# A change to a kernel

A Trainium2 kernel in Tile for eight cores. Each change is traced through the code before it is run; then its result is given, and at the end why.

## The inputs

From the reference program:

~~~python
kernel_name = 'mk_adaln_d1_jaxref_r8_cfa9b4'
~~~

The reference program's inputs, by name, type and shape, before any split over the cores:

~~~text
L0_attn_x: bfloat16 [16, 256, 128]
L0_attn_w_qkv: bfloat16 [128, 3072]
L0_attn_w_o: bfloat16 [1024, 128]
L0_attn_log_p: bfloat16 [16, 1, 1]
L0_attn_log_a: bfloat16 [16, 1, 1]
L0_attn_w1: bfloat16 [32, 32]
L0_attn_b1: bfloat16 [32]
L0_attn_w2: bfloat16 [32, 16]
L0_attn_b2: bfloat16 [16]
L0_ffn_gate_w: bfloat16 [8, 128]
L0_ffn_lb_bias: bfloat16 [8]
L0_ffn_expert_gate_w: bfloat16 [8, 64, 128]
L0_ffn_expert_up_w: bfloat16 [8, 64, 128]
L0_ffn_expert_down_w: bfloat16 [8, 128, 64]
L0_ffn_shared_gate_w: bfloat16 [128, 128]
L0_ffn_shared_up_w: bfloat16 [128, 128]
L0_ffn_shared_down_w: bfloat16 [128, 128]
L0_c: bfloat16 [16, 128]
L0_wmod: bfloat16 [128, 768]
~~~

## The kernel

This version passes the check below. Parts that the changes do not touch are left out, as marked.

~~~python
import ml_dtypes
import numpy as np
import concourse.bass as bass
from concourse import mybir
F32 = mybir.dt.float32
BF = mybir.dt.bfloat16
HF = mybir.dt.float16
A = mybir.ActivationFunctionType
OP = mybir.AluOpType
AX = mybir.AxisListType
PSUM = bass.MemoryType.PSUM
BIG = 1e30
def input_shard_spec():
    m = ("core_a", "core_b", "hbm")
    return {"L0_attn_x": (m, None, None), "L0_c": (m, None)}
def _tables():
    d = np.arange(64)
    inv = 1.0 / 10000.0 ** (np.arange(0, 64, 2, dtype=np.float32) / 64.0)
    ang = np.arange(256, dtype=np.float32)[None, :] * inv[d % 32][:, None].astype(np.float32)
    cos, sin = np.cos(ang), np.sin(ang)
    sin = np.where((d < 32)[:, None], -sin, sin)
    cos, sin = np.tile(cos, (2, 1)), np.tile(sin, (2, 1))
# ... lines 23 to 42 left out
def kernel(tc, ins, outs):
# ... lines 44 to 51 left out
    with (
        tc.tile_pool(name="one", bufs=1) as one,
        tc.tile_pool(name="two", bufs=2) as two,
        tc.tile_pool(name="dram", bufs=1, space=bass.MemoryType.DRAM) as dram,
        tc.tile_pool(name="pS", bufs=3, space=PSUM) as pS,
        tc.tile_pool(name="pH", bufs=3, space=PSUM) as pH,
        tc.tile_pool(name="pM", bufs=2, space=PSUM) as pM,
        tc.manual_schedule(engines={mybir.EngineType.Activation, mybir.EngineType.SP}),
    ):
        def misc(dt=F32, n=512):
            return pM.tile([128, n], dt, name="misc", tag="misc")
        def hbank():
            return pH.tile([128, 512], F32, name="hb", tag="hb")
        def sbank():
            return pS.tile([128, 512], F32, name="S", tag="S")
        nc.scalar.preload_act_table_set("natural_log_exp_and_others")
        xs = one.tile([128, 2, 2, 128], BF, name="xs")
        wqkv = one.tile([128, 3072], BF, name="wqkv")
        cT = one.tile([128, 2], BF, name="cT")
        wmod = one.tile([128, 768], BF, name="wmod")
        cbt = one.tile([128, cb_np.shape[1]], HF, name="cbt")
        cft = one.tile([128, cf_np.shape[1]], F32, name="cft")
        prm = one.tile([16, 3], BF, name="prm")
        w1a = one.tile([16, 32], BF, name="w1a")
        w1b = one.tile([16, 32], BF, name="w1b")
        w2 = one.tile([32, 16], BF, name="w2")
        b1t = one.tile([128, 32], BF, name="b1t")
        b1c = one.tile([32, 1], BF, name="b1c")
# ... lines 80 to 94 left out
        wo = one.tile([128, 8, 128], BF, name="wo")
        nc.sync.dma_start(out=b1c[:], in_=ins["L0_attn_b1"][:].unsqueeze(1))
        cgt = [one.tile([128, 259], F32, name=f"cg{i}", tag=f"T{15 - i}") for i in range(3)]
# ... lines 98 to 100 left out
        wg = one.tile([128, 5, 128], BF, name="wg")
        wu = one.tile([128, 5, 128], BF, name="wu")
        wd = one.tile([128, 8, 64], BF, name="wd")
        wds = one.tile([128, 128], BF, name="wds")
# ... lines 105 to 110 left out
        exn = one.tile([128, 1024], BF, name="exn")
        nc.gpsimd.memset(exn[:].bitcast(F32), 0.0)
        nc.sync.dma_start(out=exn[0:8, :], in_=exn_d[:, :])
        gw = one.tile([8, 128], BF, name="gw")
        nc.sync.dma_start(out=gw[:], in_=ins["L0_ffn_gate_w"][:, :])
        lb = one.tile([1, 8], BF, name="lb")
        nc.sync.dma_start(out=lb[:], in_=ins["L0_ffn_lb_bias"][:].unsqueeze(0))
        o = 0
        def cut(n):
            nonlocal o
            r = cbt[:, o:o + n]
            o += n
            return r
# ... lines 124 to 126 left out
        QZ = one.tile([128, 32, 4, 48], HF, name="QZ")
        QY = one.tile([128, 16, 8, 32], HF, name="QY")
        Kr = one.tile([128, 8, 2, 256], HF, name="Kr")
        Va = one.tile([128, 2, 2, 16, 65], HF, name="Va")
        NP = 3
        Pt = [one.tile([128, 2, 256], HF, name=f"Pt{i}") for i in range(NP)]
        identb = one.tile([128, 128], BF, name="identb")
        nc.vector.tensor_copy(identb[:], ident)
        eps = one.tile([128, 1], F32, name="eps")
        nc.vector.memset(eps[:], -0.5)
        def layernorm(src, dst, n, act=False):
            st = two.tile([128, n, 6], F32, name="st")
            mv = two.tile([128, n, 2], F32, name="mv")
# ... lines 140 to 143 left out
            ve = two.tile([128, n], F32, name="ve")
            nc.vector.tensor_scalar(ve[:], mv[:, :, 1], 1e-5, None, OP.add)
            rs = two.tile([128, n], F32, name="rs")
            if act:
                nc.scalar.activation(rs[:], ve[:], A.Ln)
                nc.scalar.activation(rs[:], rs[:], A.Exp, scale=-0.5)
            else:
                nc.gpsimd.tensor_tensor(rs[:], ve[:], eps[:, 0:1].broadcast_to([128, n]), OP.pow)
            for i in range(n):
                nc.vector.tensor_scalar(dst[:, i, :], src[:, i, :], mv[:, i, 0:1], rs[:, i:i + 1], OP.subtract, OP.mult)
        ec = one.tile([128, 2], F32, name="ec")
        nc.scalar.activation(ec[:], cT[:], A.Exp, scale=-1.0)
        nc.vector.tensor_scalar(ec[:], ec[:], 1.0, None, OP.add)
        nc.vector.reciprocal(ec[:], ec[:])
        sc = one.tile([128, 2], HF, name="sc")
        nc.vector.tensor_tensor(sc[:], ec[:], cT[:], OP.mult)
        xh = one.tile([128, 4, 128], HF, name="xh")
        layernorm(xs.rearrange("p b k h -> p (b k) h"), xh, 4, True)
        for q in range(4):
            nc.gpsimd.memset(QZ[:, 8 * q:8 * q + 8].bitcast(F32), 0.0)
        nc.gpsimd.memset(Va[:, :, :, :, 64:65], 1.0)
        for t in Pt:
            nc.gpsimd.memset(t[:].bitcast(F32), 0.0)
        for q in range(2):
            nc.gpsimd.memset(QY[:, 8 * q:8 * q + 8].bitcast(F32), 0.0)
        pm = misc()
        for i, ch in enumerate((0, 1, 3, 4)):
            nc.tensor.matmul(pm[:, 2 * i:2 * i + 2], wmod[:, ch * 128:ch * 128 + 128], sc[:], start=True, stop=True)
        modT = one.tile([128, 4, 2], F32, name="modT")
# ... lines 173 to 176 left out
        wsw = one.tile([128, 2048], BF, name="wsw")
# ... lines 178 to 182 left out
        hT = one.tile([128, 2, 2, 128], HF, name="hT")
        px = misc(HF, 1024)
        for i in range(4):
            nc.tensor.transpose(px[:, i * 128:i * 128 + 128], xh[:, i, :], ident)
# ... lines 187 to 189 left out
        KF = one.tile([128, 256], F32, name="KF")
        KT4 = one.tile([128, 260], HF, name="KT4")
        W1S = one.tile([128, 2, 32, 4], HF, name="W1S")
        W2S = one.tile([128, 2, 16, 8], HF, name="W2S")
        W1K = one.tile([128, 32, 4], HF, name="W1K")
        KG = one.tile([128, 259], F32, name="KG")
        NX = 3
        XK = [one.tile([128, 4, 2, 256], HF, name=f"XK{i}") for i in range(NX)]
        W1C = one.tile([128, 32, 4], HF, name="W1C")
        W2C = one.tile([128, 16, 4], HF, name="W2C")
        b1p = one.tile([128, 1], F32, name="b1p")
        pp2 = one.tile([128, 3], F32, name="pp2")
        npc2 = one.tile([128, 1], F32, name="npc2")
        l4b = two.tile([128, 259], F32, name="l4b", tag="t1", bufs=4)
        def tables():
            pw = misc()
            nc.tensor.matmul(pw[:, 0:32], e8[0:16, :], w1a[:], start=True, stop=True)
            nc.tensor.matmul(pw[0:64, 32:64], e4[0:16, 0:64], w1b[:], start=True, stop=True, skip_group_check=True)
# ... lines 208 to 215 left out
            nc.vector.tensor_tensor(
                W1K[0:64], pw[0:64, 32:64].unsqueeze(2).broadcast_to([64, 32, 4]),
                mask4[0:64].unsqueeze(1).broadcast_to([64, 32, 4]), OP.mult)
            pe = misc()
            nc.tensor.matmul(pe[:, 0:3], e8[0:16, :], prm[:], start=True, stop=True)
            nc.tensor.matmul(pe[0:64, 3:6], e4[0:16, 0:64], prm[:], start=True, stop=True, skip_group_check=True)
            pp = one.tile([128, 6], F32, name="pp")
# ... lines 223 to 227 left out
            sp = one.tile([128, 6], F32, name="sp")
            sp2 = one.tile([128, 3], F32, name="sp2")
            nc.vector.scalar_tensor_tensor(sp2[:], pp2[:], -1.0, pp2[:], OP.mult, OP.max)
            nc.scalar.activation(sp2[:], sp2[:], A.Exp, scale=-1.0)
            nc.scalar.activation(sp2[:], sp2[:], A.Ln, bias=1.0)
            nc.vector.scalar_tensor_tensor(sp2[:], pp2[:], 0.0, sp2[:], OP.max, OP.add)
            nc.vector.tensor_scalar(npc2[:], sp2[:, 0:1], -1.0, None, OP.mult)
            nc.vector.scalar_tensor_tensor(sp[:], pp[:], -1.0, pp[:], OP.mult, OP.max)
            nc.scalar.activation(sp[:], sp[:], A.Exp, scale=-1.0)
            nc.scalar.activation(sp[:], sp[:], A.Ln, bias=1.0)
            nc.vector.scalar_tensor_tensor(sp[:], pp[:], 0.0, sp[:], OP.max, OP.add)
            npc = one.tile([128, 6], F32, name="npc")
            nc.vector.tensor_scalar(npc[:], sp[:], -1.0, None, OP.mult)
            yield
            nc.scalar.activation(KF[:], dist8, A.Ln, scale=sp[:, 1:2], bias=1.0)
            nc.vector.tensor_scalar(KF[:], KF[:], npc[:, 0:1], pp[:, 2:3], OP.mult, OP.add)
            nc.vector.tensor_tensor(KF[:], KF[:], future, OP.add)
            l4 = one.tile([128, 260], F32, name="l4")
            nc.scalar.activation(l4[0:64, :], dist4[0:64, :], A.Ln, scale=sp[0:64, 4:5], bias=1.0)
            nc.gpsimd.tensor_tensor(cgt[1][:], cgt[1][:], pp2[:, 2:3].broadcast_to([128, 259]), OP.add)
            nc.scalar.activation(KG[:], cgt[0][:], A.Ln, scale=sp2[:, 1:2], bias=1.0)
            nc.scalar.activation(l4b[0:64, :], cgt[2][0:64, :], A.Ln, scale=sp2[0:64, 1:2], bias=1.0)
            nc.vector.memset(KT4[64:96, :], 1.0)
            nc.vector.tensor_scalar(KT4[0:64, :], l4[0:64, :], npc[0:64, 3:4], None, OP.mult)
            yield
            nc.scalar.activation(W1K[64:65], b1t[64:65].unsqueeze(2).broadcast_to([1, 32, 4]), A.Copy)
            yield
        def tables2():
            pw = misc()
            nc.tensor.matmul(pw[0:64, 0:32], e4[0:16, 0:64], w1b[:], start=True, stop=True, tile_position=(0, 0), skip_group_check=True)
            nc.tensor.matmul(pw[64:128, 0:32], e4[0:16, 0:64], w1a[:], start=True, stop=True, tile_position=(0, 64), skip_group_check=True)
            nc.tensor.matmul(pw[:, 64:80], f4[0:32, :], w2[:], start=True, stop=True, skip_group_check=True)
            nc.tensor.matmul(pw[:, 80:81], f4[0:32, :], b1c[:], start=True, stop=True, skip_group_check=True)
            pws = two.tile([128, 96], F32, name="pws", tag="t1", bufs=4)
            nc.scalar.activation(pws[:, 0:32], pw[:, 0:32], A.Copy)
            nc.scalar.activation(pws[:, 64:81], pw[:, 64:81], A.Copy)
            nc.gpsimd.tensor_tensor(
                W1C[:], pws[:, 0:32].unsqueeze(2).broadcast_to([128, 32, 4]),
                mask4.unsqueeze(1).broadcast_to([128, 32, 4]), OP.mult)
            nc.gpsimd.tensor_tensor(
                W2C[:], pws[:, 64:80].unsqueeze(2).broadcast_to([128, 16, 4]),
                mask4.unsqueeze(1).broadcast_to([128, 16, 4]), OP.mult)
            nc.gpsimd.tensor_copy(b1p[:], pws[:, 80:81])
            yield
            nc.scalar.activation(KG[:], KG[:], A.Copy, scale=npc2[:, 0:1])
            nc.gpsimd.tensor_tensor(KG[:], KG[:], cgt[1][:], OP.add)
            k4 = two.tile([128, 259], HF, name="k4", tag="t1", bufs=4)
            nc.scalar.activation(k4[0:64, :], l4b[0:64, :], A.Copy, scale=npc2[0:64, 0:1])
            yield
            for q in range(4):
                nc.gpsimd.tensor_copy(XK[0][0:64, q], k4[0:64, 3 - q:259 - q].unsqueeze(1).broadcast_to([64, 2, 256]))
            for t in XK[1:]:
                nc.sync.dma_start(out=t[0:64], in_=XK[0][0:64])
            yield
        def warm(rhs=wqkv[:, 0:512], bank=hbank):
            nc.tensor.matmul(bank()[:, 0:512], ident, rhs, start=True, stop=True)
        rl = []
        def rope(blk, pair, isk, bank, pool2):
            csh = (coskh if isk else cosqh)[:, blk * 128:blk * 128 + 128]
            sn = (sink if isk else sinq)[:, blk * 128:blk * 128 + 128]
            r = two.tile([128, 2, 2, 2, 128], HF, name="r", bufs=4)
            rl.append(r)
            t1 = two.tile([128, 2, 2, 128], HF, name="t1", tag="t1", bufs=4)
            t2 = two.tile([128, 2, 2, 128], HF, name="t2", bufs=3)
            for s in range(2):
                pq = bank()
                cc = (8 if isk else 0) + 2 * pair + s
                rhs = hT[:, blk].rearrange("p b t -> p (b t)")
                nc.tensor.matmul(pq[:, 0:256], wqkv[:, cc * 128:cc * 128 + 128], rhs, start=True, stop=True)
                nc.tensor.matmul(pq[:, 256:512], wsw[:, cc * 128:cc * 128 + 128], rhs, start=True, stop=True)
                nc.scalar.activation(r[:, s].rearrange("p q b t -> p (q b t)"), pq[:], A.Copy)
                yield
            nc.vector.tensor_tensor(t1[:], r[:, :, 0], csh.unsqueeze(1).unsqueeze(1).broadcast_to([128, 2, 2, 128]), OP.mult)
            e2 = nc.gpsimd if pool2 else nc.vector
            e2.tensor_tensor(t2[:], r[:, :, 1], sn.unsqueeze(1).unsqueeze(1).broadcast_to([128, 2, 2, 128]), OP.mult)
            if isk:
                nc.gpsimd.tensor_tensor(Kr[:, 2 * pair:2 * pair + 2, :, blk * 128:blk * 128 + 128], t1[:], t2[:], OP.add)
            else:
                for hh in range(2):
                    pr = slice(64 * hh, 64 * hh + 64)
                    w = 16 if blk else 8
                    if blk:
                        dst = QY[pr, :, 2 * pair:2 * pair + 2, 16 * hh:16 * hh + 16].rearrange("p n s i -> p s n i")
                    else:
                        dst = QZ[pr, :, pair, :].rearrange("p n (s c) -> p s n c", s=3)[:, 0:3:2, :, 8 * hh:8 * hh + 8]
                    nc.vector.tensor_tensor(dst, t1[pr].rearrange("p s b (g i) -> p s (b g) i", i=w),
                                            t2[pr].rearrange("p s b (g i) -> p s (b g) i", i=w), OP.add)
            yield
        def vproj(blk, eng):
            for b in range(2):
                for s in range(2):
                    pv = misc()
                    nc.tensor.matmul(pv[:], hT[:, blk, b, :], wqkv[:, 2048 + 512 * s:2560 + 512 * s], start=True, stop=True)
                    dst, src = Va[:, blk, b, 8 * s:8 * s + 8, 0:64], pv.rearrange("p (h d) -> p h d", d=64)
                    if eng == "act" or (eng == "mix" and b == 0):
                        nc.scalar.activation(dst, src, A.Copy)
                    else:
                        nc.vector.tensor_copy(dst, src)
                    yield
        Ts, Sb, Xb, Gb, mxs = {}, {}, {}, {}, {}
        def tslot(u):
            i = u % 16
            return one.tile([128, 2, 16 * (i // 2 + 9)], F32, name=f"Tu{i}", tag=f"T{i}")
        def unit_a(g, act):
            n = 8 * (g + 1)
            S = sbank()
# ... lines 334 to 341 left out
            X = two.tile([128, 1024], HF, name="X", bufs=2)
            if act:
                nc.scalar.activation(X[:, 0:2 * n], S[:, 0:2 * n], A.Copy)
            else:
                nc.vector.tensor_copy(X[:, 0:2 * n], S[:, 0:2 * n])
            Sb[g], Xb[g] = S, X
        def unit_b(g):
            n = 8 * (g + 1)
            X = Xb.pop(g)
            G = two.tile([128, 4, 512], HF, name="G", bufs=2)
            for hf in range(2):
                H = hbank()
                m0 = (252 if hf == 0 else 248) - 8 * g
                nc.tensor.matmul(H[:, 0:2 * n], W1K[0:65].rearrange("p c r -> p (c r)"),
                                 KT4[0:65, m0:m0 + n].unsqueeze(1).broadcast_to([65, 2, n]), start=True, stop=False)
                nc.tensor.matmul(H[:, 0:2 * n], W1S[:, hf].rearrange("p c r -> p (c r)"), X[:, 0:2 * n], start=False, stop=True)
                nc.scalar.activation(G[:, hf, 0:2 * n], H[:, 0:2 * n], A.Gelu)
            Gb[g] = G
        def unit_c(g):
            n = 8 * (g + 1)
            S, G = Sb.pop(g), Gb.pop(g)
# ... lines 363 to 365 left out
            T = tslot(g)[:, :, 0:n]
            mx = one.tile([128, 2], F32, name=f"mx{g}")
            for b in range(2):
                nc.vector.tensor_tensor_reduce(
                    T[:, b, :], S[:, b * n:b * n + n], KF[:, 248 - 8 * g:248 - 8 * g + n], -1.0, 3e38, OP.add, OP.min, mx[:, b:b + 1])
            nc.gpsimd.tensor_tensor(T, T, mx.unsqueeze(2).broadcast_to([128, 2, n]), OP.subtract)
            Ts[g] = T
        Dr = {}
        XRa = []
        def group_a(p, engines):
            n = 16 * (p + 1)
            X = two.tile([128, 1024], HF, name="X", bufs=2)[:, 0:4 * n].rearrange("p (k f) -> p k f", k=2)
            for kb in range(2):
                S = sbank()
# ... lines 380 to 385 left out
                if engines[kb] == "act":
                    nc.scalar.activation(X[:, kb], S[:, 0:2 * n], A.Copy)
                else:
                    with tc.high_priority(offset=200):
                        nc.vector.tensor_copy(X[:, kb], S[:, 0:2 * n])
            D = Dr[p] = dram.tile([16, 16, 2, n], HF, name=f"D{p}")
            nc.sync.dma_start(out=D[:].rearrange("(k h) i b n -> (h i) k (b n)", k=2), in_=X)
        def group_r(p):
            n = 16 * (p + 1)
            D = Dr.pop(p)
            if not XRa:
                XRa.append(one.tile([128, 2, 2, 512], HF, name="XRa", tag="wsw"))
            m0 = 240 - 16 * p
            nc.sync.dma_start(out=XK[p % NX][64:128].rearrange("p q b m -> p (q b) m")[:, :, m0:m0 + n],
                              in_=D[:].rearrange("h (r q) b n -> (h r) (q b) n", q=4))
            XR = XRa[0][:, p % 2, :, 0:2 * n]
            src = D[:].rearrange("h (r z s) b n -> s (h r) z (b n)", z=2, s=2)
            for s_ in range(2):
                nc.sync.dma_start(out=XR[64 * s_:64 * s_ + 64], in_=src[s_])
        def group_u(p):
            n = 16 * (p + 1)
            XR = XRa[0][:, p % 2, :, 0:2 * n]
            for z in range(2):
                u = 2 * p + z
                T = Ts[u] = tslot(u)[:, :, 0:n]
                c0 = 242 - 16 * p - 2 * z
                nc.gpsimd.tensor_tensor(T, XR[:, z].rearrange("p (b n) -> p b n", b=2), KG[:, c0:c0 + n].unsqueeze(1).broadcast_to([128, 2, n]), OP.add)
        def group_b(p, q, heat):
            n = 16 * (p + 1)
            m0 = 240 - 16 * p
            if q == 0:
                Gb[p, 0] = two.tile([128, 4, 512], HF, name="G", bufs=2)
            H = hbank()
            if heat:
                nc.tensor.matmul(H[:, 0:heat], ident, wqkv[:, 0:heat], start=True, stop=True)
            nc.tensor.matmul(H[:, 0:2 * n], W1C.rearrange("p c r -> p (c r)"), XK[p % NX][:, q, :, m0:m0 + n], start=True, stop=True)
            nc.scalar.activation(Gb[p, 0][:, q, 0:2 * n], H[:, 0:2 * n], A.Gelu, bias=b1p[:, 0:1])
        def group_c(p, z):
            n = 16 * (p + 1)
            u = 2 * p + z
            G, T = Gb[p, 0], Ts[u]
            R = sbank()
            for s_ in range(2):
                nc.tensor.matmul(R[64 * s_:64 * s_ + 64, 0:2 * n], W2C.rearrange("p h r -> p (h r)"), G[:, 2 * z + s_, 0:2 * n],
                                 start=True, stop=True, tile_position=(0, 64 * s_), skip_group_check=True)
            mx = mxs[u] = one.tile([128, 2], F32, name=f"mx{u}")
            for b in range(2):
                nc.vector.tensor_tensor_reduce(
                    T[:, b, :], R[:, b * n:b * n + n], T[:, b, :], -1.0, 3e38, OP.add, OP.min, mx[:, b:b + 1])
        PT = [one.tile([128, 2, k + 1, 16, 128], HF, name=f"PT{k}") for k in range(2)]
        late = []
        def unit_exp(u, bs=(0, 1), onact=False):
            k = u // 16
            n = 8 * (u + 1) if k == 0 else 16 * (u // 2 + 1)
            P = Pt[u % NP]
            if k == 0:
                nc.scalar.activation(P[:, :, 0:n], Ts[u], A.Exp, scale=-1.0)
            else:
                for b in bs:
                    nc.scalar.activation(P[:, b, 0:n], Ts[u][:, b, :], A.Exp, scale=-1.0, bias=mxs[u][:, b:b + 1])
            while late:
                late.pop(0)()
# ... lines 448 to 454 left out
            if k == 0:
                ii = 8 * u
                nc.vector.tensor_copy(
                    PT[0][:, :, 0, :, ii:ii + 8], pt[:, :, 0, :].rearrange("p b (h i) -> p b h i", i=8))
            else:
                i0, z = 16 * (u // 2 - 8), u % 2
                for b in bs:
                    dst = PT[1][:, b, :, :, i0:i0 + 16].rearrange("p j h (r z s) -> p z j s h r", z=2, s=2)[:, z]
                    src = pt[:, b].rearrange("p j (s h r) -> p j s h r", s=2, r=4)
                    if onact:
                        late.append(lambda dst=dst, src=src: nc.scalar.activation(dst, src, A.Copy))
                    else:
                        nc.vector.tensor_copy(dst, src)
        woG = one.tile([128, 2, 8, 128], HF, name="woG")
        dwG = one.tile([128, 2, 5, 128], HF, name="dwG")
        wgT = one.tile([128, 5, 128], BF, name="wgT")
        wuT = one.tile([128, 5, 128], BF, name="wuT")
        gwT = one.tile([128, 8], BF, name="gwT")
        def prep():
            pg = misc()
            for b in range(2):
                for i, ch in enumerate((2, 5)):
                    nc.tensor.matmul(pg[:, b * 256 + i * 128:b * 256 + i * 128 + 128], sc[:, b:b + 1].broadcast_to([128, 128]),
                                     wmod[:, ch * 128:ch * 128 + 128], start=True, stop=True)
            yield
            mg = two.tile([128, 512], HF, name="mg", tag="t1", bufs=4)
            sg = two.tile([128, 512], HF, name="sgn", tag="t1", bufs=4)
            gab = one.tile([128, 2, 2, 128], HF, name="gab")
            nc.scalar.activation(mg[:], pg[:], A.Abs)
            nc.vector.tensor_scalar(sg[:], pg[:], 0.0, 2.0, OP.is_ge, OP.mult)
            nc.vector.tensor_scalar(mg[:], mg[:], 0.25, None, OP.max)
            nc.vector.scalar_tensor_tensor(gab.rearrange("p b i h -> p (b i h)"), sg[:], -1.0, mg[:], OP.add, OP.mult)
            for b in range(2):
                nc.gpsimd.tensor_tensor(woG[:, b], wo[:], gab[:, b, 0].unsqueeze(1).broadcast_to([128, 8, 128]), OP.mult)
            yield
            for src, dst in ((wg, wgT), (wu, wuT)):
                pw_ = misc(BF, 1024)
                for i in range(5):
                    nc.tensor.transpose(pw_[:, i * 128:i * 128 + 128], src[:, i, :], identb[:])
                yield
                nc.scalar.activation(dst.rearrange("p k h -> p (k h)"), pw_[:, 0:640], A.Copy)
                yield
            pd = misc(BF, 1024)
            for i in range(4):
                nc.tensor.transpose(pd[:, i * 128:i * 128 + 128], wd[:, 2 * i:2 * i + 2, :].rearrange("p e i -> p (e i)"), identb[:])
# ... lines 500 to 503 left out
            for b in range(2):
                nc.vector.scalar_tensor_tensor(
                    dwG[:, b], pd[:, 0:640].rearrange("p (k h) -> p k h", k=5), 0.5,
                    gab[:, b, 1].unsqueeze(1).broadcast_to([128, 5, 128]), OP.mult, OP.mult)
                yield
        x1 = one.tile([128, 2, 2, 128], F32, name="x1")
        hid = one.tile([128, 2, 5, 2, 128], HF, name="hid")
        stat = one.tile([128, 2, 2, 16], HF, name="stat")
        ones = one.tile([128, 128], HF, name="ones")
        onesb = one.tile([1, 128], BF, name="onesb")
        nc.vector.memset(onesb[:], 1.0)
        nsT0 = one.tile([128, 256], BF, name="nsT0")
        nsT1 = one.tile([128, 2, 128], BF, name="nsT1")
        nc.gpsimd.memset(nsT0[:].bitcast(F32), 0.0)
        nc.gpsimd.memset(nsT1[:].bitcast(F32), 0.0)
        x1h = one.tile([128, 2, 2, 128], HF, name="x1h")
        nc.vector.memset(ones[:], 1.0)
        def attn_out(k, bank, ev, bs=(0, 1), lag=0):
            for b in bs:
                On = two.tile([128, 16, 64], HF, name="On")
                for h0, h1 in ((0, 6), (6, 11), (11, 16)):
# ... lines 525 to 530 left out
                    ri = two.tile([128, 6], F32, name="ri")
# ... lines 532 to 539 left out
                OT = two.tile([128, 8, 128], HF, name="OT")
                if ev == "act":
                    nc.scalar.activation(OT.rearrange("p k t -> p (k t)"), pot[:], A.Copy)
                elif ev == "dve":
                    nc.vector.tensor_copy(OT.rearrange("p k t -> p (k t)"), pot[:])
                else:
                    nc.vector.tensor_copy(OT[:, 0:4].rearrange("p k t -> p (k t)"), pot[:, 0:512])
                    nc.scalar.activation(OT[:, 4:8].rearrange("p k t -> p (k t)"), pot[:, 512:1024], A.Copy)
                yield
                for _ in range(lag):
# ... lines 550 to 553 left out
                nc.vector.tensor_tensor(x1[:, k, b, :], pa[:, 0:128], xs[:, b, k, :], OP.add)
                nc.gpsimd.tensor_copy(x1h[:, k, b, :], x1[:, k, b, :])
                yield
        def attn_out1(b, avb, prb, engines):
            On = two.tile([128, 16, 64], HF, name="On")
            OT = two.tile([128, 8, 128], HF, name="OT")
            pa = []
            def av(h0, h1):
                nh = h1 - h0
                po = avb[h0 // 6]()
                pov = po[:, 0:nh * 65].rearrange("p (h d) -> p h d", d=65)
                for h in range(h0, h1):
                    for jb in range(2):
                        nc.tensor.matmul(pov[:, h - h0, :], PT[1][:, b, jb, h, :], Va[:, jb, b, h, :], start=jb == 0, stop=jb == 1)
                ri = two.tile([128, 6], F32, name="ri")
                nc.vector.reciprocal(ri[:, 0:nh], pov[:, :, 64])
                nc.vector.tensor_tensor(On[:, h0:h1, :], pov[:, :, 0:64], ri[:, 0:nh].unsqueeze(2).broadcast_to([128, nh, 64]), OP.mult)
            def tr(c0, c1, eng):
                pot = sbank().bitcast(HF)
                for i in range(c0, c1):
                    nc.tensor.transpose(pot[:, (i - c0) * 128:(i - c0) * 128 + 128], On[:, 2 * i:2 * i + 2, :].rearrange("p h d -> p (h d)"), ident)
                dst = OT[:, c0:c1].rearrange("p k t -> p (k t)")
                if eng == "act":
                    nc.scalar.activation(dst, pot[:, 0:(c1 - c0) * 128], A.Copy)
                else:
                    nc.vector.tensor_copy(dst, pot[:, 0:(c1 - c0) * 128])
            def proj(c0, c1):
                if not pa:
                    pa.append(prb())
                for i in range(c0, c1):
                    nc.tensor.matmul(pa[0][:, 0:128], OT[:, i, :], woG[:, b, i, :], start=i == 0, stop=i == 7)
# ... lines 585 to 599 left out
            nc.vector.tensor_tensor(x1[:, 1, b, :], pa[0][:, 0:128], xs[:, b, 1, :], OP.add)
            nc.gpsimd.tensor_copy(x1h[:, 1, b, :], x1[:, 1, b, :])
            yield
        def ffn(k, bank):
            xh2 = two.tile([128, 2, 128], HF, name="xh2")
# ... lines 605 to 607 left out
            h2 = two.tile([128, 2, 128], HF, name="h2")
# ... lines 609 to 618 left out
            sg = two.tile([128, 2, 8], F32, name="sg")
            nc.scalar.activation(sg[:], pl[:, 0:16].rearrange("p (b e) -> p b e", b=2), A.Tanh, scale=0.5)
            nc.vector.tensor_scalar(sg[:], sg[:], 1.0, 0.5, OP.add, OP.mult)
            m8 = two.tile([128, 2, 8], F32, name="m8")
            rp = two.tile([128, 2, 8], F32, name="rp")
            for b in range(2):
                nc.vector.max(m8[:, b, :], sg[:, b, :])
            dn = two.tile([128, 2], F32, name="dn")
# ... lines 627 to 630 left out
            nsel = two.tile([128, 2, 8], BF, name="nsel")
# ... lines 632 to 638 left out
            nc.vector.tensor_scalar(stat[:, k, :, 8:16], rp[:], 0.0, None, OP.is_lt)
            nc.vector.reciprocal(dn[:], dn[:])
            for b in range(2):
                nc.vector.scalar_tensor_tensor(stat[:, k, b, 0:8], sg[:, b, :], dn[:, b:b + 1], stat[:, k, b, 8:16], OP.mult, OP.mult)
            yield
            yield
            h2f = h2.rearrange("p b t -> p (b t)")
            def gate_up(ck):
                pg = bank()
                gt = pg[:, 0:256]
                masked = ck < 4
                nc.tensor.matmul(gt, wgT[:, ck, :], h2f, start=True, stop=not masked, skip_group_check=True)
                if masked:
                    nc.tensor.matmul(gt, exn[:, ck * 128:ck * 128 + 128], nsT0[:], start=False, stop=True, skip_group_check=True)
                nc.tensor.matmul(pg[:, 256:512], wuT[:, ck, :], h2f, start=not masked, stop=True, skip_group_check=True)
                return pg
            prev = None
            for ck in range(6):
                cur = gate_up(ck) if ck < 5 else None
                if prev is not None:
                    th = two.tile([128, 256], F32, name="th")
                    u = two.tile([128, 256], HF, name="u")
                    v = two.tile([128, 256], HF, name="v")
                    nc.scalar.activation(th[:], prev[:, 0:256], A.Tanh, scale=0.5)
                    nc.scalar.activation(u[:], prev[:, 256:512], A.Copy)
                    nc.vector.scalar_tensor_tensor(v[:], th[:], 1.0, prev[:, 0:256], OP.add, OP.mult)
                    nc.gpsimd.tensor_tensor(hid[:, k, ck - 1].rearrange("p b t -> p (b t)"), v[:], u[:], OP.mult)
                prev = cur
                yield
        def ffn_late(b, bank, tbank, lbank, mid=None):
            k = 1
            xh2 = two.tile([128, 1, 128], HF, name="xl")
            st = two.tile([128, 6], F32, name="sta")
            mv = two.tile([128, 2], F32, name="mva")
            ve = two.tile([128, 1], F32, name="vea")
            rs = two.tile([128, 1], F32, name="rsa")
            nc.vector.bn_stats(st[:], x1[:, k, b, :])
            nc.vector.bn_aggr(mv[:], st[:])
            nc.vector.tensor_scalar(ve[:], mv[:, 1:2], 1e-5, None, OP.add)
            nc.gpsimd.tensor_tensor(rs[:], ve[:], eps[:], OP.pow)
            yield
            nc.vector.tensor_scalar(xh2[:, 0, :], x1[:, k, b, :], mv[:, 0:1], rs[:], OP.subtract, OP.mult)
            yield
            h2 = two.tile([128, 128], HF, name="hl")
            pl = lbank()
            nc.tensor.matmul(pl[:, 0:8], onesb[:], lb[:], start=True, stop=False, skip_group_check=True)
            ph = tbank().bitcast(HF)
            nc.tensor.transpose(ph[:, 0:128], xh2[:, 0, :], ident)
            nc.vector.tensor_scalar(h2[:], ph[:, 0:128], modT[:, 3, b:b + 1], modT[:, 2, b:b + 1], OP.mult, OP.add)
            yield
            nc.tensor.matmul(pl[:, 0:8], h2[:], gwT[:], start=False, stop=True, skip_group_check=True)
            yield
            sg = two.tile([128, 8], F32, name="sl")
            nc.scalar.activation(sg[:], pl[:, 0:8], A.Tanh, scale=0.5)
            groups = ((0, 1), (2, 3), (4,))
            pgs = []
            def gate_up(cks):
                pg = bank()
                m = len(cks)
                for j, ck in enumerate(cks):
                    nc.tensor.matmul(pg[:, j * 128:j * 128 + 128], wgT[:, ck, :], h2[:], start=j == 0, stop=False, skip_group_check=True)
                for j, ck in enumerate(cks):
                    nc.tensor.matmul(pg[:, (m + j) * 128:(m + j) * 128 + 128], wuT[:, ck, :], h2[:], start=False, stop=cks[0] == 4, skip_group_check=True)
                return pg
            def mask(pg, cks):
                for j, ck in enumerate(cks):
                    if ck < 4:
                        nc.tensor.matmul(pg[:, j * 128:j * 128 + 128], exn[:, ck * 128:ck * 128 + 128], nsT1[:, b], start=False, stop=j == 1, skip_group_check=True)
            nc.vector.tensor_scalar(sg[:], sg[:], 1.0, 0.5, OP.add, OP.mult)
            m8 = two.tile([128, 8], F32, name="ml")
            rp = two.tile([128, 8], F32, name="rl")
            nc.vector.max(m8[:], sg[:])
            dn = two.tile([128, 1], F32, name="dl")
            nc.vector.scalar_tensor_tensor(dn[:], m8[:, 0:1], 1e-8, m8[:, 1:2], OP.add, OP.add)
            nc.vector.memset(m8[:, 2:8], -1.0)
            nc.vector.match_replace(rp[:], m8[:], sg[:], -1.0)
            pgs = [gate_up(groups[0])]
            yield
            sel = two.tile([128, 8], BF, name="el")
            nc.vector.tensor_scalar(sel[:], rp[:], 0.0, None, OP.is_ge)
            nc.vector.tensor_scalar(stat[:, k, b, 8:16], rp[:], 0.0, None, OP.is_lt)
            nc.vector.reciprocal(dn[:], dn[:])
            nc.vector.scalar_tensor_tensor(stat[:, k, b, 0:8], sg[:], dn[:], stat[:, k, b, 8:16], OP.mult, OP.mult)
            yield
            pn = bank().bitcast(BF)
            nc.tensor.transpose(pn[0:8, 0:128], sel[:], identb[:])
            nsT = nsT1[:, b]
            nc.vector.tensor_copy(nsT[0:8, :], pn[0:8, 0:128])
            yield
            if mid:
                mid()
            for gi, cks in enumerate(groups):
                pg = pgs[gi]
                w = len(cks) * 128
                if gi < 2:
                    pgs.append(gate_up(groups[gi + 1]))
                mask(pg, cks)
                th = two.tile([128, 256], F32, name="th")
                u = two.tile([128, 256], HF, name="u")
                v = two.tile([128, 256], HF, name="v")
                nc.scalar.activation(th[:, 0:w], pg[:, 0:w], A.Tanh, scale=0.5)
                nc.scalar.activation(u[:, 0:w], pg[:, w:2 * w], A.Copy)
                nc.vector.scalar_tensor_tensor(v[:, 0:w], th[:, 0:w], 1.0, pg[:, 0:w], OP.add, OP.mult)
                yield
                dst = hid[:, k, 2 * gi:2 * gi + 2, b, :] if gi < 2 else hid[:, k, 4:5, b, :]
                nc.vector.tensor_tensor(dst, v[:, 0:w].rearrange("p (k t) -> p k t", t=128), u[:, 0:w].rearrange("p (k t) -> p k t", t=128), OP.mult)
                yield
        def run(g):
            for _ in g:
                pass
        def chain(*gens):
            for g in gens:
                yield from g
        def sidebank():
            cyc[0] += 1
            return (sbank, hbank)[cyc[0] % 2]()
        def step(g, n=1):
            for _ in range(n):
                next(g, None)
        def group_loop(p0, p1, side, engines, heat):
            for p in range(p0, p1):
                group_u(p)
                group_b(p, 0, heat)
                step(side)
                group_b(p, 1, heat)
                if p + 3 < p1:
                    group_a(p + 3, engines)
                if p + 2 < p1:
# ... lines 767 to 777 left out
        def mlp_phase(gs, side, per, act):
            gs = list(gs)
            unit_a(gs[0], act)
            for i, g in enumerate(gs):
                if i + 1 < len(gs):
                    unit_a(gs[i + 1], act)
                unit_b(g)
                if i:
                    unit_c(gs[i - 1])
                step(side, per(g))
            unit_c(gs[-1])
            run(side)
        cyc = [0]
        def anybank():
            cyc[0] += 1
            return (sbank, hbank, misc)[cyc[0] % 3]()
        tb = tables()
        step(tb)
        for i in range(4):
            run(rope(0, i, True, anybank, i > 0))
            warm()
            run(rope(0, i, False, anybank, False))
            warm()
            if i == 2:
                step(tb)
        run(tb)
        for _ in range(5):
            warm(rl[-2][:, 0].rearrange("p q b t -> p (q b t)"))
        side = chain(*[rope(1, i, isk, misc, isk) for i in range(4) for isk in (True, False)], vproj(0, "act"), vproj(1, "mix"))
        rs_ = side
        side = chain((next(rs_) for _ in range(9)), tables2(), rs_)
        step(side, 2)
        mlp_phase(range(0, 16), side, lambda g: 3 if g < 4 else 2, False)
        side = prep()
        for g in range(0, 16):
            if g in (4, 7, 11):
                group_a({4: 8, 7: 9, 11: 10}[g], ("act", "dve"))
            if g in (8, 12):
                group_r(8 + (g == 12))
            unit_exp(g)
            step(side, 1)
        run(side)
        side = chain(attn_out(0, misc, "dve", (0, 1), 1), ffn(0, misc))
        with tc.manual_schedule(engines={mybir.EngineType.PE}):
            group_loop(8, 16, side, ("act", "dve"), 0)
        for g in range(16, 32):
            unit_exp(g, (0,))
        ff = side
        side = attn_out1(0, (misc, sbank, sbank), misc, ("dve", "dve", "dve"))
        for g in range(16, 32):
            unit_exp(g, (1,), g in (19, 22, 25, 28, 30))
            if g > 16 and g % 2 == 0:
                step(side)
        run(side)
        mine = one.tile([128, 8], F32, name="mine")
        every = one.tile([128, 8, 8], F32, name="every")
        def exchange():
            pst = anybank()
            for i in range(4):
                nc.tensor.matmul(pst[:, 0:16], ones[:], stat[:, i // 2, i % 2, :], start=i == 0, stop=i == 3)
            psv = pst[:, 0:16].rearrange("p (f e) -> p f e", e=2)
            for e in range(2):
                nc.vector.tensor_copy(mine[64 * e:64 * e + 64, :], psv[64 * e:64 * e + 64, :, e])
            with tc.collective(replica_groups=[list(range(8))], shared_outs=[every[:]], sems=1) as cc:
                (sem,) = cc.sems
                inc = cc.remote_dma_broadcast_einops(every[:], mine[:], remote_sem=sem, repeat="R p f -> S p R f")
                cc.wait_inc(sem, inc, acquire=[every[:]])
        wm = one.tile([128, 4], F32, name="wm")
        def weights():
            tot = one.tile([128, 2, 4], F32, name="tot")
            nc.vector.tensor_reduce(tot.rearrange("p s c -> p (s c)"), every[:].rearrange("p r f -> p f r"), axis=AX.X, op=OP.add)
            yield
            cnt = one.tile([128, 4], F32, name="cnt")
            nc.vector.tensor_scalar(cnt[:], tot[:, 1, :], 1.0, None, OP.max)
            yield
            nc.vector.reciprocal(cnt[:], cnt[:])
            yield
            nc.vector.tensor_tensor(wm[:], cnt[:], tot[:, 0, :], OP.mult)
            yield
        wt = weights()
        at = attn_out1(1, (hbank, hbank, hbank), hbank, ("act", "act", "act"))
        f0, f1 = ffn_late(0, sidebank, misc, hbank), ffn_late(1, sidebank, sidebank, sidebank, exchange)
        def walk(seq):
            for it in seq:
                if it is at or it is f1 or it is wt:
                    with tc.high_priority(offset=300):
                        step(it)
                else:
                    step(it)
        PE, DVE = mybir.EngineType.PE, mybir.EngineType.DVE
        with tc.manual_schedule(engines={PE}):
            walk((f0, at, at, at, ff, at, at, at, f0, at))
        with tc.manual_schedule(engines={PE, DVE}):
            walk((at, f0, f1, f0, ff, f0, f1, f0, f1, f0, f1, ff, f1, f1, f1))
            walk((f0, f0, f0, f0, f0, f0, f1, f1, wt, f1, wt, f1, wt, f1, wt, f1))
            run(ff)
            run(f0)
            run(f1)
        dwS = one.tile([128, 2, 4, 128], HF, name="dwS")
        for ck in range(4):
            if ck % 2:
                nc.scalar.activation(dwS[:, :, ck, :], dwG[:, :, ck, :], A.Copy, scale=wm[:, ck:ck + 1])
            else:
                nc.vector.tensor_scalar(dwS[:, :, ck, :], dwG[:, :, ck, :], wm[:, ck:ck + 1], None, OP.mult)
        fin = one.tile([128, 2, 256], BF, name="fin")
        fulls = one.tile([128, 2, 8, 256], BF, name="fulls", tag="QY")
        full = [fulls[:, b] for b in range(2)]
        for b in range(2):
            pf = anybank()
            for par in range(2):
                for k in range(2):
                    dst = pf[64 * k:64 * k + 64, par * 128:par * 128 + 128]
                    nc.tensor.matmul(dst, ident[:, par::2], x1h[:, k, b, :], start=par == 0, stop=False, tile_position=(0, 64 * k), skip_group_check=True)
            for ck in (4, 0, 1, 2, 3):
                for par in range(2):
                    for k in range(2):
                        dst = pf[64 * k:64 * k + 64, par * 128:par * 128 + 128]
                        rhs = dwS[:, b, ck, :] if ck < 4 else dwG[:, b, 4, :]
                        nc.tensor.matmul(dst, hid[:, k, ck, b, par::2], rhs, start=False, stop=ck == 3 and par == 1, tile_position=(0, 64 * k), skip_group_check=True)
            if b:
                nc.scalar.activation(fin[:, b, :], pf[:, 0:256], A.Copy)
            else:
                nc.vector.tensor_copy(fin[:, b, :], pf[:, 0:256])
        with tc.collective(replica_groups=[list(range(8))], shared_outs=[fulls[:]], sems=2) as cc:
# ... lines 902 to 908 left out
~~~

## The check

Each version is built for the chip and then run in the instruction-level simulator with its race detector on. The run must end, and the outputs must be finite and agree with the reference within bounds. A version can fail by a data race, a semaphore race, a deadlock, NaN or inf, wrong values, a read of memory that it has not written, or a refusal by the build. The simulator fills memory that was never written with NaN and refuses most reads of bytes that still belong to an earlier tile. Tile gives a tile its slot at its first write; tiles of one tag take their slots in the order in which the code first writes them, while other ready work may be reordered; a deadlock over slots is found when the kernel is built.

## Change 1, to the kernel above

~~~diff
--- before.py
+++ after.py
@@ -656,8 +656,8 @@
             for ck in range(6):
                 cur = gate_up(ck) if ck < 5 else None
                 if prev is not None:
-                    th = two.tile([128, 256], F32, name="th")
-                    u = two.tile([128, 256], HF, name="u")
+                    th = two.tile([128, 256], F32, name="th", bufs=3)
+                    u = two.tile([128, 256], HF, name="u", bufs=3)
                     v = two.tile([128, 256], HF, name="v")
                     nc.scalar.activation(th[:], prev[:, 0:256], A.Tanh, scale=0.5)
                     nc.scalar.activation(u[:], prev[:, 256:512], A.Copy)
@@ -690,6 +690,7 @@
             yield
             sg = two.tile([128, 8], F32, name="sl")
             nc.scalar.activation(sg[:], pl[:, 0:8], A.Tanh, scale=0.5)
+            yield
             groups = ((0, 1), (2, 3), (4,))
             pgs = []
             def gate_up(cks):
@@ -724,25 +725,40 @@
             nc.tensor.transpose(pn[0:8, 0:128], sel[:], identb[:])
             nsT = nsT1[:, b]
             nc.vector.tensor_copy(nsT[0:8, :], pn[0:8, 0:128])
-            yield
             if mid:
                 mid()
-            for gi, cks in enumerate(groups):
-                pg = pgs[gi]
+            yield
+            held = {}
+            def start(gi):
+                cks, pg = groups[gi], pgs[gi]
                 w = len(cks) * 128
                 if gi < 2:
                     pgs.append(gate_up(groups[gi + 1]))
                 mask(pg, cks)
-                th = two.tile([128, 256], F32, name="th")
-                u = two.tile([128, 256], HF, name="u")
-                v = two.tile([128, 256], HF, name="v")
+                th = two.tile([128, 256], F32, name="th", bufs=3)
+                u = two.tile([128, 256], HF, name="u", bufs=3)
                 nc.scalar.activation(th[:, 0:w], pg[:, 0:w], A.Tanh, scale=0.5)
                 nc.scalar.activation(u[:, 0:w], pg[:, w:2 * w], A.Copy)
+                held[gi] = th, u
+            def finish(gi):
+                w, pg = len(groups[gi]) * 128, pgs[gi]
+                th, u = held[gi]
+                v = two.tile([128, 256], HF, name="v")
                 nc.vector.scalar_tensor_tensor(v[:, 0:w], th[:, 0:w], 1.0, pg[:, 0:w], OP.add, OP.mult)
                 yield
                 dst = hid[:, k, 2 * gi:2 * gi + 2, b, :] if gi < 2 else hid[:, k, 4:5, b, :]
-                nc.vector.tensor_tensor(dst, v[:, 0:w].rearrange("p (k t) -> p k t", t=128), u[:, 0:w].rearrange("p (k t) -> p k t", t=128), OP.mult)
-                yield
+                eng = nc.gpsimd if b == 0 else nc.vector
+                eng.tensor_tensor(dst, v[:, 0:w].rearrange("p (k t) -> p k t", t=128), u[:, 0:w].rearrange("p (k t) -> p k t", t=128), OP.mult)
+                yield
+            start(0)
+            yield
+            start(1)
+            yield
+            yield from finish(0)
+            start(2)
+            yield
+            yield from finish(1)
+            yield from finish(2)
         def run(g):
             for _ in g:
                 pass
@@ -832,7 +848,7 @@
         mine = one.tile([128, 8], F32, name="mine")
         every = one.tile([128, 8, 8], F32, name="every")
         def exchange():
-            pst = anybank()
+            pst = misc()
             for i in range(4):
                 nc.tensor.matmul(pst[:, 0:16], ones[:], stat[:, i // 2, i % 2, :], start=i == 0, stop=i == 3)
             psv = pst[:, 0:16].rearrange("p (f e) -> p f e", e=2)
@@ -868,17 +884,16 @@
         with tc.manual_schedule(engines={PE}):
             walk((f0, at, at, at, ff, at, at, at, f0, at))
         with tc.manual_schedule(engines={PE, DVE}):
-            walk((at, f0, f1, f0, ff, f0, f1, f0, f1, f0, f1, ff, f1, f1, f1))
-            walk((f0, f0, f0, f0, f0, f0, f1, f1, wt, f1, wt, f1, wt, f1, wt, f1))
+            walk((at, f0, f1, f0, ff, f0, f0, f1, f0, f1, f0, f1, ff, f1, f0, f1, f0, f1, f1))
+            walk((f0, f0, f0, f0, f1, f0, f0, f0, f1, f1, f1, wt, f1, f1, wt, f1, wt, f1, wt, f1))
             run(ff)
             run(f0)
             run(f1)
         dwS = one.tile([128, 2, 4, 128], HF, name="dwS")
-        for ck in range(4):
-            if ck % 2:
-                nc.scalar.activation(dwS[:, :, ck, :], dwG[:, :, ck, :], A.Copy, scale=wm[:, ck:ck + 1])
-            else:
-                nc.vector.tensor_scalar(dwS[:, :, ck, :], dwG[:, :, ck, :], wm[:, ck:ck + 1], None, OP.mult)
+        for b in range(2):
+            nc.scalar.activation(dwS[:, b, 3, :], dwG[:, b, 3, :], A.Copy, scale=wm[:, 3:4])
+            for ck in range(3):
+                nc.vector.tensor_scalar(dwS[:, b, ck, :], dwG[:, b, ck, :], wm[:, ck:ck + 1], None, OP.mult)
         fin = one.tile([128, 2, 256], BF, name="fin")
         fulls = one.tile([128, 2, 8, 256], BF, name="fulls", tag="QY")
         full = [fulls[:, b] for b in range(2)]
~~~

### Trace

1. The hunks, in order.
 - `ffn`: tags `th` and `u` go from 2 to 3 buffers.
 - `ffn_late`: a `yield` follows the Tanh into `sl`.
 - `ffn_late` tail: `mid()` moves ahead of a yield, and the loop becomes `start`/`finish`. Tags `th`, `u`, `v`, tile `hid` and the `pgs` banks are involved, and the `b == 0` product moves to `nc.gpsimd`.
 - `exchange`: `pst` comes from `misc`, so `cyc` is not advanced there.
 - `walk`: two new sequences.
 - `dwS`: split by `b`; ck 3 goes on ACT, ck 0..2 on DVE.

2. Segments of the new `ffn_late`, cut at yields: 1 pow; 2 `xh2`; 3 `pl`, `ph`, `h2`; 4 `pl` close; 5 Tanh; 6 `max`, `match_replace`, `pgs[0]`; 7 `sel`, `stat`; 8 `pn`, `nsT`, `mid`; 9 start(0); 10 start(1); 11 v0; 12 product 0; 13 start(2); 14 v1; 15 product 1; 16 v2; 17 product 2.

3. Walk by hand. The first walk gives f0 1 and 2, seven steps of `at` and one of `ff`. The second gives at 8, f0 3, f1 1, f0 4, ff, f0 5, f0 6, f1 2, f0 7, f1 3, f0 8, f1 4, ff, f1 5, f0 9, f1 6, f0 10, f1 7, f1 8. The third gives f0 11–14, f1 9, f0 15–17, f1 10–12, wt, f1 13, 14, wt, f1 15, wt, f1 16, wt, f1 17. The `run` calls finish the remainder.

4. Does `exchange` read `stat` before it is written? It runs in f1 8. `stat[:, 1, 0]` comes from f0 7, and `stat[:, 1, 1]` from f1 7, both earlier. For k=0, `ff` has had three walk steps by then; in the old sequence f1 8 also came after exactly three `ff` steps. The steps that `ff` took before the walks are unaltered. No half of `stat` is missing. `at` likewise still has eight steps before f1 1 reads `x1[:, 1, 1]`.

5. `sidebank` order: call 1 f0 pg0 (f0 6), 2 and 3 f1 `pl` and `ph`, 4 `pn` of f0, 5 f0 pg1, 6 f1 pg0, 7 f0 pg2, 8 `pn` of f1, 9 f1 pg1, 10 f1 pg2. The calls alternate between two tags of three banks. Odd calls share one tag: pg0, `ph`, pg1, pg2, then f1 pg1.

6. Can call 7 find no free bank? PE, DVE and ACT are in program order here, so with no bank free, a bank whose last reader waits behind the blocked write, by data or by its engine's order, would deadlock. At f0 10 the live odd-tag tiles are f0 pg0 (read last in f0 11) and f0 pg1 (f0 14). `ph` of f1 ended in f1 3, and `pl` of f0, on `hbank`, ended with the Tanh of f0 5. Two are live, so the third bank is available. A strict rotation would instead collide with pg0. But in the old order pg0, `ph`, f1 pg0, pg1 also put a fourth odd call before pg0's reader, which a three-slot rotation could not have admitted; slots are taken as they become free.

7. Call 9 at f1 9 follows f0 14. Only f0 pg2 is live on that tag. Even calls: `pl` of f1 is live f1 3–5, `pn` dies within f0 8, f1 pg0 is live f1 6–11, `pn` of f1 dies within f1 8, f1 pg2 comes at f1 10. At most two are live. Starting with the other parity only swaps the two tags, and f0's `pl` is dead by call 1 anyway.

8. `misc` has two banks. In the printed gate loop `ffn(0, misc)` holds one `prev` across a yield, and two only inside a step. By f1 8 `stat` of k=0 is written, and printed code after it has two bare yields and then that loop. `pst` needs one bank, written and read wholly inside `exchange`: one plus one is two. `ph` of f0 is also on `misc`, and ends in f0 3. The omitted lines of `ffn` hold its earlier banks and are not guessed at.

9. Tag `th`: f0 writes th0 (9) and th1 (10), reads th0 in 11, writes th2 in 13 and reads th1 in 14. At f1 9 only th2 is live. f1 10 comes after f0 16 has read th2. At most two or three coexist. An `ff` step keeps no `th` across its yield.

10. Tag `u`: u0 is read in 12, u2 written in 13, u1 read in 15. At f1 9, u1 and u2 of f0 are live, and f1's u0 takes the third slot. With two buffers this would wait on f0 15, whose v operand comes from f0 14; three leave no such question. By f1 10 all of f0's are read. Tag `v` has two slots, and each v is read one segment after its write, so it cannot stack up.

11. New GpSimd operands: `v`, `u` and `hid` are all SBUF HF. The Trainium skill says GpSimd cannot access PSUM, and none of the three is PSUM. For gi=2 the shapes are [128, 1, 128] on all three sides. Every access is to a Tile tile, so the later `hid` matmul is ordered after that GpSimd write.

12. PSUM accumulation: `gate_up` sets `start=j == 0` for the first matmul in its own bank; `mask` adds later with `start=False`. The longer interval between them could matter only if something else wrote to that bank in between, such as another group or a transpose. The Trainium skill says `first_mm` clears a whole bank's bits in the written quadrants, but two live tiles never share a bank, and pg stays live until `finish`. Sums survive.

13. Names: `pgs` is rebound in f's segment 6 before `start` runs; `start(1)` appends pgs[2] before `start(2)` reads it; `held[gi]` is set before each `finish(gi)`. `nsT1[:, b]` is filled in segment 8 before `mask` in 9. The per-call tags `sl`, `ml`, `rl`, `dl`, `el` see one tile per call and have two slots, so overlap of f0 and f1 fits.

14. Exchange moving earlier: could its wait block GpSimd products of f0, and these block its send? The send needs `mine`, which needs `pst` and `stat`, all before f0 11 in program order. No core's send depends on f0 12. `wt` reads `every` after `acquire=[every[:]]`, so its value is complete. wt's four stages all run before `dwS`.

15. `dwS`: for each b, ck 3 by ACT and 0, 1, 2 by DVE cover all eight blocks, each [128, 128] with a [128, 1] F32 scale. The last `anybank` pair sees a different `cyc`, but all earlier banks have been read.

16. Space: `th` adds 1024 bytes and `u` 512 per partition. Growth is 1.5 KiB, and the total cannot be formed because the widths of `cbt` and `cft` are not printed.

17. Weighing: no fault was found. The riskiest new access is the first write of f0 pg2 in f0 10 while pg0 and pg1 are both held; three banks and the end of `ph` inside f1 3 close it. The remaining doubt lies in the omitted `ffn` banks beside `pst`. The forecast is a pass.

Verdict before the run: it passes the check (chance of passing: 85 in 100).

### Result

The version passed the check.

## Why change 1 passed

A near version deadlocked:

~~~text
concourse.bass_interp.DeadlockException: Deadlock detected!
Tile hb_2359 (needed by I-2360, InstMatmult from kernel.py::852) is waiting for a slot of tag 'hb' (without tag= or offset=, a tile's tag is its name) of pool 'pH' (bufs=3); all of that tag's slots are held by hb_2288, hb_2318, hb_2342.
Tile th_2374 (needed by I-2376, InstActivation from kernel.py::740) is waiting for a slot of tag 'th' (without tag= or offset=, a tile's tag is its name) of pool 'two' (bufs=2); all of that tag's slots are held by th_2325, th_2347.
If the tiles on a line above must be live at the same time, raise bufs= for their tag or give some of them another tag.
[cut]
~~~

From that version to this one (the hunks that bear on the fault; 3 others are left out):

~~~diff
--- before.py
+++ after.py
@@ -736,6 +736,6 @@
                     pgs.append(gate_up(groups[gi + 1]))
                 mask(pg, cks)
-                th = two.tile([128, 256], F32, name="th")
-                u = two.tile([128, 256], HF, name="u")
+                th = two.tile([128, 256], F32, name="th", bufs=3)
+                u = two.tile([128, 256], HF, name="u", bufs=3)
                 nc.scalar.activation(th[:, 0:w], pg[:, 0:w], A.Tanh, scale=0.5)
                 nc.scalar.activation(u[:, 0:w], pg[:, w:2 * w], A.Copy)
@@ -848,5 +849,5 @@
         every = one.tile([128, 8, 8], F32, name="every")
         def exchange():
-            pst = anybank()
+            pst = misc()
             for i in range(4):
                 nc.tensor.matmul(pst[:, 0:16], ones[:], stat[:, i // 2, i % 2, :], start=i == 0, stop=i == 3)
~~~

The place most likely to break is the bank for `pst`. `exchange` runs as `mid()` in f1's eighth step, after f0's tenth and before its eleventh. At that point f0's pg0, pg1 and pg2 are all live, on one `sidebank` tag of three slots, because the first read that frees one, v0 (`scalar_tensor_tensor`), comes in f0's eleventh step. `pst = misc()` takes `pst` off that tag.

The near version has `pst = anybank()`. Its message says `hb_2359`, needed by a matmul, waits while `hb_2288`, `hb_2318` and `hb_2342` hold every slot; by line and position these are `pst` and, likely, pg0, pg1 and pg2. PE and DVE follow program order under `manual_schedule`, so the copies of `pst` into `mine` precede v0 on DVE. `pst` waits for v0 to free pg0, and v0 waits behind the copies.

The `th_2374` line likely follows from this: the third `th`, of `start(2)`, waits for v0 to release the first. In program order at most two `th` are live, so `bufs=3` there alone would not break the cycle (not run). The deciding rule, that a tile waits for a slot of its tag, comes from the message; the order comes from the code.

On a chip. No chip run of this version is shown, and a pass in the simulator leaves that open.

The trace in hindsight. The forecast was right. Step 8 decided it: `pst` is on `misc`, written and read inside `exchange`. Step 6 counted pg0, pg1 and the third bank for pg2, but did not go on to say that all three are held when `pst` is drawn, nor join to that step 14's order, which already puts `mine` before f0 11, where v0 is. So the benefit of moving `pst` was seen only in part. Step 9's "At most two or three" is loose; by the walk the maximum is two. Steps 4 and 8 partly rested on left-out lines of `ffn`; the pass settles, for the build, the doubt about its banks beside `pst`.

To carry over. When a helper that draws a bank is called between the steps of another generator, count the tiles of that tag held at the call, and check whether their last reader sits behind the helper's own readers on an engine kept in program order.
